# A change to a kernel

A Trainium2 kernel in raw Bass. Each change is traced through the code before it is run; then its result is given, and at the end why.

## The inputs

From the reference program:

~~~python
kernel_name = 'mk_xattn_ffn_d1_seqx_r2_37bf70'
~~~

The reference program's inputs, by name, type and shape:

~~~text
x: float32 [4, 1024, 1024]
ctx_2048: float32 [4, 1024, 1024]
L0_ffn_gate_w: float32 [1024, 32]
L0_ffn_w_gate: float32 [32, 1024, 704]
L0_ffn_w_up: float32 [32, 1024, 704]
L0_ffn_w_down: float32 [32, 704, 1024]
L0_ffn_sw_gate: float32 [1024, 1408]
L0_ffn_sw_up: float32 [1024, 1408]
L0_ffn_sw_down: float32 [1408, 1024]
~~~

## The kernel

This version passes the check below. Parts that the changes do not touch are left out, as marked.

~~~python
from contextlib import ExitStack
import concourse.bass as bass
from concourse import mybir
F32 = mybir.dt.float32
F16 = mybir.dt.float16
I32 = mybir.dt.int32
U32 = mybir.dt.uint32
ALU = mybir.AluOpType
ACT = mybir.ActivationFunctionType
AX = mybir.AxisListType
ds = bass.ds
P = 128
B, S, H = 4, 1024, 1024
E, TOPK, GROUPS, TOPG = 32, 6, 4, 2
M = 704
KH = H // P
KM = -(-M // P)
M_LAST = M - (KM - 1) * P
T = B * S
TT = T // P
BT = S // P
CH = M // 2
FULL = T * TOPK // P
EXTRA = E - 1
SLOT_TILES = FULL + EXTRA + 1
GU_CUTS = ((0, 512), (512, 1024), (1024, 2 * M))
LATE_ROWS = EXTRA + 1 + 3
K_LAST = (KM - 1) * P
assert M_LAST * 2 == P
GU = KH * 2 * M
WCOLS = GU + KM * H
CHUNKS = KH + KM
STAGES = 4
BUF_UNIT = 64
FP8_MAX, ACT_EPS, W_EPS, LN_EPS = 448.0, 1e-4, 1e-6, 1e-5
EXP_MASK = 0x7F800000
FP8_MIN_EXP = 2.0 ** -6
FP8_ROUND = 1.5 * 2.0 ** 20
WSCALE = 256.0
HSCALE = 16.0
FAR = 2.0 ** 20
NEG = -1.0e30
class Chain:
    def __init__(self, engine, sem, base):
        self.engine, self.sem, self.base, self.n = engine, sem, base, 0
    def __call__(self, instruction):
        mark(self, instruction)
        wait_last(self)
def mark(step, instruction):
    step.n += 1
    instruction.then_inc(step.sem, 1)
def wait_last(step):
    if step.n:
        step.engine.wait_ge(step.sem, step.base + step.n)
def build(nc, x, ctx_in, gate_w, w_gate, w_up, w_down, sw_gate, sw_up, sw_down, out):
    x_rows = x.rearrange("b s d -> (b s) d")
    c_rows = ctx_in.rearrange("b s d -> (b s) d")
    o_rows = out.rearrange("b s d -> (b s) d")
    rows_x = nc.dram_tensor("rows_x", (T + SLOT_TILES * P, 2 * H), F16).ap()
    rows_d = nc.dram_tensor("rows_d", (T + SLOT_TILES * P, H), F32).ap()
    cols_x = nc.dram_tensor("cols_x", (T, 2 * H), F16).ap()
    rows_x1 = nc.dram_tensor("rows_x1", (T, H), F32).ap()
    last_row = T + SLOT_TILES * P - 1
    with ExitStack() as stack:
        def sb(name, shape, dt):
            return stack.enter_context(nc.sbuf_tensor(name, shape, dt))
        def psum(name, shape, dt):
            return stack.enter_context(nc.psum_tensor(name, shape, dt))
        def sem(name):
            return stack.enter_context(nc.semaphore(name))
        wts = sb("wts", [P, 2, 2, WCOLS], F16)
# ... lines 72 to 80 left out
        ident = sb("ident", [P, P], F16)
        ident_f = sb("ident_f", [P, P], F32)
        max_rows, max_all = sb("max_rows", [P, P], F32), sb("max_all", [P, P], F32)
        max_one = sb("max_one", [P, 1], F32)
# ... lines 85 to 121 left out
        slot_now = sb("slot_now", [P, 2, TOPK], I32)
        early = wts[:, 1, :, :].rearrange("p a c -> p (a c)")
        at_start = wts[:, 0, :, :].rearrange("p a c -> p (a c)")
        n_ct = 2 * KH * S
        cT = [area[:, 0:n_ct].rearrange("p (a k n) -> p a k n", a=2, k=KH) for area in (at_start, early)]
        xqT = xin[:, :, :].rearrange("p a (k n) -> p a k n", k=KH)
        from_c = sb("from_c", [P, TT, KH], F32)
        def area_rows(area, i):
            return area[:, n_ct + 2 * H * i:n_ct + 2 * H * (i + 1)]
        def pair(area, i):
            return area_rows(area, i).rearrange("p (a d) -> p a d", a=2)
        qin, quant, rnd, deq = ([area_rows(area, i).bitcast(F32) for area in (early, at_start)] for i in range(4))
        q_ctx = area_rows(at_start, 4)[:, 0:H]
        nat_x = pair(early, 4)
        xres, x1b = (area_rows(early, i).bitcast(F32) for i in (5, 6))
        x2nat = pair(early, 7)
        x2f = dout[:, :]
        n_hot = 2 * TT * TOPK * E
        hot, prod = (ap.rearrange("p (t k e) -> p t k e", t=TT, k=TOPK)
                     for ap in (early[:, 0:n_hot // 2], early[:, n_hot:2 * n_hot].bitcast(F32)))
        mask, pre_a, pre_b = (early[:, 2 * n_hot + TT * E * i:2 * n_hot + TT * E * (i + 1)]
                              .rearrange("p (t e) -> p t e", t=TT) for i in range(3))
        place = early[:, 2 * n_hot + TT * E * 3:2 * n_hot + TT * E * 5].bitcast(F32).rearrange("p (t e) -> p t e", t=TT)
        tab_cmp = early[0:1, 6 * H:6 * H + 2 * SLOT_TILES * E].bitcast(F32).rearrange("p (t e) -> p t e", t=SLOT_TILES)
        xsc = [early[:, 2 * H * i:2 * H * (i + 1)] for i in range(2)]
        zeros = early[:, 4 * H:6 * H]
        late = wts[:, 0, :, :].rearrange("p a c -> p (a c)").bitcast(F32)
        gat = [late[:, u * TOPK * H:(u + 1) * TOPK * H].rearrange("p (k d) -> p k d", k=TOPK) for u in range(2)]
        total = [late[:, (2 * TOPK + u) * H:(2 * TOPK + u + 1) * H] for u in range(2)]
        a_rows = [late[:, (2 * TOPK + 2 + u) * H:(2 * TOPK + 3 + u) * H] for u in range(2)]
        ps_t = psum("ps_t", [P, 2, H], F16)
        ps_gu = psum("ps_gu", [P, 4, 512], F32)
        ps_gu_flat = ps_gu[:, :, :].rearrange("p a n -> p (a n)")
        ps_d = psum("ps_d", [P, 2, 512], F32)
        ps_d_flat = ps_d[:, :, :].rearrange("p a n -> p (a n)")
        ps_logits = ps_gu[:, 0, 0:E]
        ps_max = ps_gu[:, 1, 0:2 * P].rearrange("p (a n) -> p a n", a=2)
        ps_t_ctx = ps_gu[:, 2, :].bitcast(F16).rearrange("p (k n) -> p k n", k=KH)
        const_ready, pool_step, gw_in, gw_step, gw_ready = (sem(n) for n in (
            "const_ready", "pool_step", "gw_in", "gw_step", "gw_ready"))
        conv_step, conv_done, weights_ready = (sem(n) for n in ("conv_step", "conv_done", "weights_ready"))
        kinds = ("x", "ctx")
        qin_in, qin_free, rounded, deq_ready = ([sem(f"{n}_{kind}") for kind in kinds]
            for n in ("qin_in", "qin_free", "rounded", "deq_ready"))
        unrounded_x, ctx_high = sem("unrounded_x"), sem("ctx_high")
        nat_high, nat_ready = sem("nat_high"), sem("nat_ready")
        max_turned, max_step, max_spread = (sem(n) for n in ("max_turned", "max_step", "max_spread"))
        xres_in, block_max, block_max_all, ctr_done, ctr_free = (sem(n) for n in (
            "xres_in", "block_max", "block_max_all", "ctr_done", "ctr_free"))
        var_q_ready, std_q_ready, scale_q_ready, norm_q = (sem(n) for n in (
            "var_q_ready", "std_q_ready", "scale_q_ready", "norm_q"))
        var_l_ready, std_l_ready, scale_l_ready, norm_l = (sem(n) for n in (
            "var_l_ready", "std_l_ready", "scale_l_ready", "norm_l"))
        x1_free, x2_high, x2_ready = (sem(n) for n in ("x1_free", "x2_high", "x2_ready"))
        tr_done, tr_free, attn_done, logits_done, logits_free, x1_out, x2_out = (sem(n) for n in (
            "tr_done", "tr_free", "attn_done", "logits_done", "logits_free", "x1_out", "x2_out"))
        ctx_step, mean_step, scale_step, x_step, ln_step, top_step = (sem(n) for n in (
            "ctx_step", "mean_step", "scale_step", "x_step", "ln_step", "top_step"))
        route_step, top_ready, sig_ready, mask_ready, rank_done, rank_used, slots_ready, tables_ready, pad_out = (
            sem(n) for n in ("route_step", "top_ready", "sig_ready", "mask_ready", "rank_done", "rank_used",
                             "slots_ready", "tables_ready", "pad_out"))
        xt_out = sem("xt_out")
        xin_in, xt_in, gu_done, silu_done = (sem(n) for n in ("xin_in", "xt_in", "gu_done", "silu_done"))
        hid_done, hid_high, hid_low, ht_in, down_done, d_free, d_out = (sem(n) for n in (
            "hid_done", "hid_high", "hid_low", "ht_in", "down_done", "d_free", "d_out"))
        act_turn, dve_turn, pool_turn = (sem(n) for n in ("act_turn", "dve_turn", "pool_turn"))
        comb_step, comb_done, o_out = (sem(n) for n in ("comb_step", "comb_done", "o_out"))
        zeros_ready, zeros_out = sem("zeros_ready"), sem("zeros_out")
        stage_in = [sem(f"stage_in{i}") for i in range(STAGES)]
        xsc_in = [sem(f"xsc_in{u}") for u in range(2)]
        scat_out = [sem(f"scat_out{u}") for u in range(2)]
        gat_in = [sem(f"gat_in{u}") for u in range(2)]
        side_in = [sem(f"side_in{u}") for u in range(2)]
        CONSTS = 12
        X, CTX = 0, 1
        LEAD = 3
        CLEAD = BT + 2
        X_SETS = 2 * TT
        N_ALL = TT + FULL
        N_MAX = TT + SLOT_TILES
        assert TT % 2 == 0 and N_ALL % 2 == 0 and N_MAX % 2 == 0
        CTX_STEPS, MEAN_STEPS, X_STEPS, LN_STEPS, TOP_STEPS, COMB_STEPS = 5, 2, 6, 3, 10, 6
        def scale_of_ctx(c, k):
            return from_c[:, ds(c, 1), k:k + 1].rearrange("p a k -> p (a k)")
        def stage_of(o, c):
            return (o * CHUNKS + c) % STAGES
        def loads_of(o, c):
            return sum((g % STAGES) == stage_of(o, c) for g in range(o * CHUNKS + c + 1))
        def set_of_x(i):
            return i if isinstance(i, int) and i < 2 else i * 2 - 2
        def set_of_x2(i):
            return X_SETS - TT + i if isinstance(i, int) and i >= TT - 2 else i * 2 + 3
        pair_loads = [sum(g % STAGES == st for g in range(2 * CHUNKS)) for st in range(STAGES)]
        block = stack.enter_context(nc.Block())
        @block.sync
        def _(sp):
# ... lines 218 to 234 left out
            def load_q(kind, i):
                sp.wait_ge(qin_free[kind], i + 1)
                sp.dma_start(qin[kind], (x_rows, c_rows)[kind][ds(i * P, P), :]).then_inc(qin_in[kind], 16)
            def load_res(i):
                sp.wait_ge(x1_free, i + 1)
                sp.dma_start(xres, x_rows[ds(i * P, P), :]).then_inc(xres_in, 16)
            def store_x1(i):
                sp.wait_ge(x1_free, i + 2)
                sp.dma_start(rows_x1[ds(i * P, P), :], x1b).then_inc(x1_out, 16)
            def store_x2(i):
                sp.wait_ge(x2_ready, i + 2)
                sp.dma_start(rows_x[ds(i * P, P), :], x2nat.rearrange("p a d -> p (a d)")).then_inc(x2_out, 16)
            def store_xt(i):
                sp.wait_ge(tr_free, set_of_x2(i) + 2)
                sp.dma_start(cols_x[ds(i * P, P), :], xT_pair[:, 0, :, :].rearrange("p k n -> p (k n)")).then_inc(xt_out, 16)
            load_q(CTX, 0)
# ... lines 251 to 260 left out
            load_q(CTX, CLEAD)
            def around(i, x=True, ctx=True, cols=True):
                store_x1(i)
                if not isinstance(i, int) or i < TT - 1:
                    load_res(i + 1)
                if x:
                    load_q(X, i + (LEAD + 1))
                if ctx:
                    load_q(CTX, i + (CLEAD + 1))
                store_x2(i)
                if cols:
                    store_xt(i - 1)
# ... lines 273 to 289 left out
            def zero_tile(t):
                sp.dma_start(rows_d[ds((N_ALL + t) * P, P), :], zeros.bitcast(F32)).then_inc(zeros_out, 16)
# ... lines 292 to 313 left out
            def side(i, u):
                sp.dma_start(total[u], rows_x1[ds(i * P, P), :]).then_inc(side_in[u], 16)
                sp.dma_start(a_rows[u], rows_d[ds(i * P, P), :]).then_inc(side_in[u], 16)
            def store_out(i, u):
                sp.wait_ge(comb_done, i + 1)
                sp.dma_start(o_rows[ds(i * P, P), :], total[u]).then_inc(o_out, 16)
# ... lines 320 to 330 left out
        def _(pool):
# ... lines 332 to 337 left out
            g.memset(max_rows[:, :], 0.0).then_inc(const_ready, 1)
            g.memset(ident_f[:, :], 0.0).then_inc(pool_step, 1)
            pool.wait_ge(pool_step, 3)
            g.affine_select(out=ident_f[:, :], in_=ident_f[:, :], compare_op=ALU.not_equal, fill=1.0, base=0,
                            pattern=[[-1, P]], channel_multiplier=1).then_inc(const_ready, 1)
            g.affine_select(out=ident[:, :], in_=ident[:, :], compare_op=ALU.not_equal, fill=1.0, base=0,
# ... lines 344 to 346 left out
            g.iota(iota_e[:, :], pattern=[[1, E]], base=0, channel_multiplier=0,
                   allow_small_or_imprecise_dtypes=True).then_inc(const_ready, 1)
            g.iota(iota_p[:, :], pattern=[[0, 1]], base=0, channel_multiplier=1,
                   allow_small_or_imprecise_dtypes=True).then_inc(const_ready, 1)
            g.iota(iota_t[:, :], pattern=[[1, SLOT_TILES]], base=0, channel_multiplier=0,
                   allow_small_or_imprecise_dtypes=True).then_inc(const_ready, 1)
            g.iota(row_n[:, :], pattern=[[1, LATE_ROWS]], base=N_ALL, channel_multiplier=0,
                   allow_small_or_imprecise_dtypes=True).then_inc(const_ready, 1)
            g.memset(amax[:, :, :], 0.0).then_inc(const_ready, 1)
            for kind in (X, CTX):
                pool.sem_inc(deq_ready[kind], 1)
            pool.sem_inc(x2_ready, 1)
            def split_piece(o, c, buf, pair=0):
                st = stage_of(o, c)
                cols, at = (2 * M, c * 2 * M) if c < KH else (H, GU + (c - KH) * H)
                high, low = wts[:, buf, 0, at:at + cols], wts[:, buf, 1, at:at + cols]
                raw = stage[:, st, 0:cols]
                step = pair * (4 * CHUNKS) + 2 * (o * CHUNKS + c)
                pool.wait_ge(stage_in[st], pair * (32 * pair_loads[st]) + 32 * loads_of(o, c))
                pool.sem_inc(pool_turn, 1)
                g.tensor_scalar(high, raw, WSCALE, 1.0, ALU.mult, ALU.mult).then_inc(conv_step, 1)
                g.tensor_scalar(raw, raw, WSCALE, 1.0, ALU.mult, ALU.mult).then_inc(conv_step, 1)
                pool.wait_ge(conv_step, step + 2)
                g.tensor_tensor(low, raw, high, ALU.subtract).then_inc(conv_done, 1)
            def dequantise_x(i):
                pool.wait_ge(rounded[X], i + 1)
                g.tensor_tensor(quant[X], quant[X], rnd[X], ALU.subtract).then_inc(unrounded_x, 1)
                pool.wait_ge(unrounded_x, i + 1)
                g.tensor_tensor(deq[X].rearrange("p (k n) -> p k n", k=KH),
                                quant[X].rearrange("p (k n) -> p k n", k=KH),
                                from_q[:, X, :].unsqueeze(2).to_broadcast([P, KH, P]),
                                ALU.mult).then_inc(deq_ready[X], 1)
            def unround_ctx(c):
                pool.wait_ge(rounded[CTX], c + 1)
                pool.wait_ge(ctr_done, c + 1)
                pool.sem_inc(pool_turn, 1)
                g.tensor_tensor(q_ctx, quant[CTX], rnd[CTX], ALU.subtract).then_inc(deq_ready[CTX], 1)
            def low_of_nat(i):
                pool.wait_ge(nat_high, i + 1)
                g.tensor_tensor(nat_x[:, 1, :], deq[X], nat_x[:, 0, :], ALU.subtract).then_inc(nat_ready, 1)
            def low_of_x2(i):
                pool.wait_ge(x2_high, i + 1)
                g.tensor_tensor(x2nat[:, 1, :], x2f, x2nat[:, 0, :], ALU.subtract).then_inc(x2_ready, 1)
            def beside(i, ctx=True, x2=True):
                dequantise_x(i + (LEAD - 1))
                low_of_nat(i + (LEAD - 1))
                if x2:
                    low_of_x2(i)
                if ctx:
                    unround_ctx(i + (CLEAD - 1))
            with pool.Fori(0, BT) as c:
                unround_ctx(c)
            dequantise_x(0)
            low_of_nat(0)
            beside(-1, x2=False)
            with pool.Fori(0, TT - CLEAD + 1) as i:
                beside(i)
            for i in range(TT - CLEAD + 1, TT):
                if i < TT - LEAD + 1:
                    beside(i, ctx=False)
                else:
                    low_of_x2(i)
                if i == TT - CLEAD + 1:
                    pool.wait_ge(attn_done, TT - BT)
                    pool.wait_ge(ctr_done, TT + 1)
                split_piece(0, i - (TT - CLEAD + 1), 0)
            for c in range(CLEAD - 1, CHUNKS):
                split_piece(0, c, 0)
            pool.wait_ge(conv_done, CHUNKS)
# ... lines 416 to 420 left out
            def pad_four(q):
                g.tensor_copy(pad_now[:, :], pad_idx[:, ds(q * 4, 4)]).then_inc(pool_step, 1)
                pool.wait_ge(pool_step, q + 5)
                pool.sem_inc(pool_turn, 1)
                for u in range(4):
                    g.indirect_dma_start(
                        out=rows_x, out_offset=bass.IndirectOffsetOnAxis(ap=pad_now[:, u:u + 1], axis=0),
                        in_=zeros, in_offset=None, bounds_check=last_row, oob_is_err=False).then_inc(pad_out, 16)
# ... lines 429 to 469 left out
            def gather(i, u, step):
                g.tensor_copy(slot_now[:, u, :], slot[:, ds(i, 1), :].rearrange("p a k -> p (a k)")
                              ).then_inc(pool_step, 1)
                pool.wait_ge(pool_step, step)
                pool.sem_inc(pool_turn, 1)
                for k in range(TOPK):
                    g.indirect_dma_start(
                        out=gat[u][:, k, :], out_offset=None, in_=rows_d,
                        in_offset=bass.IndirectOffsetOnAxis(ap=slot_now[:, u, k:k + 1], axis=0),
                        bounds_check=last_row, oob_is_err=False).then_inc(gat_in[u], 16)
# ... lines 480 to 482 left out
            with pool.Fori(1, TT // 2) as q:
                for u in range(2):
                    pool.wait_ge(comb_done, q * 2 + (u - 1))
                    gather(q * 2 + u, u, q * 2 + (u + 1 + step0))
        @block.tensor
        def _(pe):
            def transposes(src, to=ps_t):
                for a in range(2):
                    for k in range(KH):
                        last = nc.tensor.transpose(to[:, a, k * P:(k + 1) * P], src[:, a, k * P:(k + 1) * P],
                                                   ident[:, :])
                return last
            def three(dst, high, low, w_high, w_low, first, last):
                n = len(dst)
                for a, (left, right) in enumerate(((high, w_high), (high, w_low), (low, w_high))):
                    for c in range(n):
                        ins = nc.tensor.matmul(dst[c], left, right[c], start=(first and a == 0),
                                               stop=(last and a == 2))
                return ins
            pe.wait_ge(const_ready, CONSTS)
            pe.wait_ge(gw_ready, 1)
            pe.sem_inc(ctr_done, 1)
            def tr(src, t, ready, n):
                pe.wait_ge(ready, n)
                pe.wait_ge(tr_free, t + 1)
                transposes(src).then_inc(tr_done, 1)
            def tr_ctx(c):
                pe.wait_ge(deq_ready[CTX], c + 2)
                pe.wait_ge(ctr_free, c + 1)
                for k in range(KH):
                    last = nc.tensor.transpose(ps_t_ctx[:, k, :], q_ctx[:, k * P:(k + 1) * P], ident[:, :])
                last.then_inc(ctr_done, 1)
            def turn_max(c):
                pe.wait_ge(block_max, c + 1)
                nc.tensor.transpose(ps_max[:, 0, :], max_rows[:, :], ident_f[:, :]).then_inc(max_turned, 1)
            def spread_max(c):
                pe.wait_ge(max_spread, c + 1)
                nc.tensor.transpose(ps_max[:, 1, :], max_all[:, :], ident_f[:, :]).then_inc(block_max_all, 1)
            def tr_q(i):
                tr(nat_x, set_of_x(i), nat_ready, i + 1)
            def tr_x2(i):
                tr(x2nat, set_of_x2(i), x2_ready, i + 2)
            def attend(i, b, x2_too=True):
                pe.wait_ge(tr_free, set_of_x(i) + 2)
                pe.wait_ge(ctr_free, (b + 1) * BT + 1)
                pe.wait_ge(x1_free, i + 1)
                for k in range(KH):
                    if x2_too and k == 3:
                        tr_x2(i - 2)
                    ins = three([ps_d[:, c, :] for c in range(2)], xqT[:, 0, k, :], xqT[:, 1, k, :],
                                [cT[b % 2][:, 0, k, c * 512:(c + 1) * 512] for c in range(2)],
                                [cT[b % 2][:, 1, k, c * 512:(c + 1) * 512] for c in range(2)], k == 0, k == KH - 1)
                ins.then_inc(attn_done, 1)
            def logits(i):
                pe.wait_ge(tr_free, set_of_x2(i) + 2)
                pe.wait_ge(logits_free, i + 1)
                for k in range(KH):
                    ins = three([ps_logits], xT[:, 0, k, :], xT[:, 1, k, :], [gw[:, 0, k * E:(k + 1) * E]],
                                [gw[:, 1, k * E:(k + 1) * E]], k == 0, k == KH - 1)
                ins.then_inc(logits_done, 1)
# ... lines 543 to 551 left out
            tr_q(0)
            def step(i, b, x2=True, ctx=True, ctx_max=True):
                attend(i, b, x2_too=x2)
                if isinstance(i, int) and i == 0:
                    turn_max(BT + 1)
                    spread_max(BT + 1)
                if ctx_max:
                    turn_max(i + CLEAD)
                tr_q(i + 1)
                if x2:
# ... lines 562 to 564 left out
                if ctx_max:
                    spread_max(i + CLEAD)
            step(0, 0, x2=False)
            step(1, 0, x2=False)
            with pe.Fori(2, BT) as i:
                step(i, 0)
            with pe.Fori(BT, 2 * BT) as i:
                step(i, 1)
            with pe.Fori(2 * BT, TT - CLEAD) as i:
                step(i, 2)
            with pe.Fori(TT - CLEAD, 3 * BT) as i:
                step(i, 2, ctx_max=False)
            with pe.Fori(3 * BT, TT - 1) as i:
# ... lines 578 to 585 left out
            for c in range(2):
                nc.tensor.matmul(ps_gu[:, c, :], upper[:, :],
                                 mask[:, c * half:(c + 1) * half, :].rearrange("p t e -> p (t e)"),
                                 start=True, stop=False)
                nc.tensor.matmul(ps_gu[:, c, :], ones[:, :],
                                 pre_b[:, c * half:(c + 1) * half, :].rearrange("p t e -> p (t e)"),
                                 start=False, stop=True)
            nc.tensor.matmul(ps_gu[:, 2, 0:E], ones[:, :], mask[:, TT - 1, :], start=True, stop=False)
            nc.tensor.matmul(ps_gu[:, 2, 0:E], ones[:, :], pre_b[:, TT - 1, :], start=False,
                             stop=True).then_inc(rank_done, 1)
            pe.wait_ge(rank_used, 1)
            def gate_up(n, buf, u):
                for k in range(KH):
                    at = k * 2 * M
                    ins = three([ps_gu_flat[:, a:b] for a, b in GU_CUTS], xT_pair[:, u, k, :],
                                xT_pair[:, u, KH + k, :], [wts[:, buf, 0, at + a:at + b] for a, b in GU_CUTS],
                                [wts[:, buf, 1, at + a:at + b] for a, b in GU_CUTS], k == 0, k == KH - 1)
                ins.then_inc(gu_done, 1)
            def down(n, buf, u):
                outs = [ps_d[:, c, :] for c in range(2)]
                def weights(half, k, rows=P):
                    at = GU + k * H
                    return [wts[0:rows, buf, half, at + c * 512:at + (c + 1) * 512] for c in range(2)]
# ... lines 609 to 612 left out
                for c in range(2):
                    ins = nc.tensor.matmul(outs[c], hT[0:M_LAST, u, KM - 1, :], weights(1, KM - 1, M_LAST)[c],
                                           start=False, stop=True)
                ins.then_inc(down_done, 1)
            def entry_of(n):
                entry = pe.value_load(tile_tab[0:1, ds(n, 1)], min_val=1, max_val=4 * BUF_UNIT - 1)
                return entry & (BUF_UNIT - 1), (entry >> 6) & 1, (entry >> 7) & 1
            def by_buffer(product, n, which, u):
                if isinstance(which, int):
                    product(n, which, u)
                    return
                with pe.If(which < 1):
                    product(n, 0, u)
                with pe.Else():
                    product(n, 1, u)
            def tile(n, u, entry=None, first=False):
                ready, buf, buf_before = entry_of(n) if entry is None else entry
                pe.wait_ge(weights_ready, ready)
                pe.wait_ge(xt_in, n * 16 + 16)
                if not first:
                    pe.wait_ge(hid_done, n)
                by_buffer(gate_up, n, buf, u)
                if not first:
                    pe.wait_ge(ht_in, n * 16)
                    pe.wait_ge(d_free, n)
                    by_buffer(down, n - 1, buf_before, 1 - u)
            def drain_tile(n, buf, u):
                pe.wait_ge(ht_in, n * 16 + 16)
                pe.wait_ge(d_free, n + 1)
                by_buffer(down, n, buf, u)
            tile(0, 0, (1, 0, None), first=True)
            tile(1, 1, (1, 0, 0))
            with pe.Fori(1, TT // 2) as q:
# ... lines 646 to 663 left out
        def _(act):
            a = nc.scalar
            act.sem_inc(tr_free, 1)
            act.sem_inc(norm_l, 1)
            act.sem_inc(d_free, 1)
            act.sem_inc(d_out, 16)
            act.sem_inc(x1_out, 16)
            act.sem_inc(x2_out, 16)
            def take(high, low, ps):
                for half, to in enumerate((high, low)):
                    last = a.activation(to, ps[:, half, :].rearrange("p (k n) -> p k n", k=KH), ACT.Copy)
                return last
            def take_ctx(c, j, b):
                act.wait_ge(ctr_done, c + 2)
                act.sem_inc(act_turn, 1)
                for k in range(KH):
                    last = a.activation(cT[b % 2][:, 0, k, ds(j * P, P)], ps_t_ctx[:, k, :], ACT.Copy, scale=scale_of_ctx(c, k))
                last.then_inc(ctx_high, 1)
            def take_q(i):
                act.wait_ge(tr_done, set_of_x(i) + 1)
                take(xqT[:, 0], xqT[:, 1], ps_t).then_inc(tr_free, 1)
            def take_x2(i):
                act.wait_ge(tr_done, set_of_x2(i) + 1)
                if not isinstance(i, int) or i > 0:
                    act.wait_ge(xt_out, i * 16)
                    act.sem_inc(act_turn, 1)
                take(xT[:, 0], xT[:, 1], ps_t).then_inc(tr_free, 1)
            def high_of_nat(i):
                act.wait_ge(deq_ready[X], i + 2)
                a.activation(nat_x[:, 0, :], deq[X], ACT.Copy).then_inc(nat_high, 1)
            def root_q(i):
                act.wait_ge(var_q_ready, i + 1)
                a.activation(std_q[:, :], var_q[:, :], ACT.Sqrt).then_inc(std_q_ready, 1)
            def normalise_q(i):
                act.wait_ge(scale_q_ready, i + 1)
                a.activation(qin[X], qin[X], ACT.Identity, scale=scale_q[:, :], bias=shift_q[:, :]).then_inc(norm_q, 1)
            def root_l(i):
                act.wait_ge(var_l_ready, i + 1)
                a.activation(std_l[:, :], var_l[:, :], ACT.Sqrt).then_inc(std_l_ready, 1)
            def normalise_l(i):
                act.wait_ge(scale_l_ready, i + 1)
                act.wait_ge(x2_ready, i + 1)
                a.activation(x2f, x1b, ACT.Identity, scale=scale_l[:, :], bias=shift_l[:, :]).then_inc(norm_l, 1)
            def high_of_x2(i):
                act.wait_ge(norm_l, i + 2)
                act.wait_ge(x2_out, i * 16 + 16)
                a.activation(x2nat[:, 0, :], x2f, ACT.Copy).then_inc(x2_high, 1)
            def beside(i, j, b, x2_before=True, take_c=True, take_x=True, high_x=True, norm=True):
                if take_x:
                    take_q(i + 1)
                if take_c:
                    take_ctx(i + BT, j, b)
                root_l(i)
                if norm:
                    root_q(i + LEAD)
                    normalise_q(i + LEAD)
                normalise_l(i)
                if high_x:
                    high_of_nat(i + (LEAD - 1))
                if x2_before:
                    take_x2(i - 1)
                high_of_x2(i)
            with act.Fori(0, BT - 1) as c:
                take_ctx(c, c, 0)
            root_q(0)
            normalise_q(0)
            take_ctx(BT - 1, BT - 1, 0)
            root_q(1)
            normalise_q(1)
            high_of_nat(0)
            take_q(0)
            root_q(2)
            normalise_q(2)
            high_of_nat(1)
            beside(0, 0, 1, x2_before=False)
            for b in range(B - 2):
                with act.Fori(int(b == 0), BT) as j:
                    beside(j + b * BT, j, b + 1)
            with act.Fori(0, BT) as j:
                beside(j + (B - 2) * BT, j, B - 1)
            with act.Fori(TT - BT, TT - LEAD) as i:
                beside(i, None, None, take_c=False)
            beside(TT - 3, None, None, take_c=False, norm=False)
            beside(TT - 2, None, None, take_c=False, norm=False, high_x=False)
            beside(TT - 1, None, None, take_c=False, norm=False, high_x=False, take_x=False)
            take_x2(TT - 1)
            act.wait_ge(top_ready, 1)
            a.activation(top_w[:, :, :], top_w[:, :, :], ACT.Sigmoid, scale=1.0 / WSCALE).then_inc(sig_ready, 1)
            def load_x(n, row):
                act.dma_start(xin[:, :, :].rearrange("p a d -> p (a d)"), rows_x[ds(row, P), :]).then_inc(xin_in, 16)
            def turn_x(n, u):
                act.wait_ge(xin_in, (n - TT) * 16 + 16)
                act.sem_inc(act_turn, 1)
                act.dma_start_transpose(xT_pair[:, u, :, :],
                                        xin[:, :, :].rearrange("p a d -> p (a d)")).then_inc(xt_in, 16)
            def load_t(n, i, u):
                if not isinstance(n, int) or n > 0:
                    act.wait_ge(xt_in, n * 16)
                act.dma_start(xT_pair[:, u, :, :].rearrange("p k n -> p (k n)"),
                              cols_x[ds(i * P, P), :]).then_inc(xt_in, 16)
            def xin_free(n):
                act.wait_ge(xt_in, n * 16 + 16)
            def silu(n):
                a.activation(sil[:, :, :].rearrange("p a c -> p (a c)"), ps_gu_flat[:, 0:M], ACT.Silu, scale=1.0 / WSCALE).then_inc(silu_done, 1)
            def high_of_hidden(n, first=False):
                act.wait_ge(hid_done, n + 1)
                if not first:
                    act.wait_ge(ht_in, n * 16)
                a.activation(hid_hl[:, 0:M], hid[:, :, :].rearrange("p a c -> p (a c)"), ACT.Copy)\
                    .then_inc(hid_high, 1)
            n_tiles = None
            def turn_h(n, u, used=True):
                act.wait_ge(hid_high, n + 1)
                act.wait_ge(hid_low, n + 1)
                if used:
                    act.wait_ge(down_done, n if n is n_tiles else n - 1)
                act.sem_inc(act_turn, 1)
                act.dma_start_transpose(hT[:, u, :, :], hid_hl[:, :]).then_inc(ht_in, 16)
            def store_d(n):
                act.wait_ge(down_done, n + 1)
                act.wait_ge(d_out, n * 16 + 16)
                a.activation(dout[:, :], ps_d_flat, ACT.Copy, scale=1.0 / (WSCALE * HSCALE)).then_inc(d_free, 1)
                act.wait_ge(d_free, n + 2)
                act.dma_start(rows_d[ds(n * P, P), :], dout[:, :]).then_inc(d_out, 16)
            def tile(n, u, next_row=None, next_cols=None, first=False, turn=False, used=True, store=True, fresh=False):
                act.wait_ge(gu_done, n + 1)
                silu(n)
                high_of_hidden(n, first)
                turn_h(n, u, used)
                if next_cols is not None:
                    load_t(n + 2, next_cols, u)
                if turn:
                    turn_x(n + 2, u)
                if next_row is not None:
                    if not fresh:
                        xin_free(n + 2)
                    load_x(n + 3, next_row)
# ... lines 801 to 805 left out
            load_t(1, 1, 1)
            tile(0, 0, next_cols=2, first=True, used=False, store=False)
            tile(1, 1, next_cols=3, used=False)
            with act.Fori(1, TT // 2 - 2) as q:
# ... lines 810 to 814 left out
            for u in range(2):
                act.wait_ge(scat_out[u], 16 * TOPK * TT // 2)
            tile(TT - 3, 1, TT * P, next_cols=TT - 1, fresh=True)
            with act.Fori(TT // 2 - 1, N_ALL // 2 - 2) as q:
                for u in range(2):
                    tile(q * 2 + u, u, (q * 2 + (u + 3)) * P, turn=True)
            tile(N_ALL - 4, 0, (N_ALL - 1) * P, turn=True)
            n_tiles = act.value_load(count_tab[0:1, 0:1], min_val=N_ALL, max_val=N_MAX)
            act.wait_ge(zeros_out, 16 * (EXTRA + 1))
            def late(n, u):
                row = act.value_load(row_tab[0:1, ds(n - (N_ALL - 3), 1)], min_val=0, max_val=N_MAX - 1)
                tile(n, u, row * P, turn=True)
            late(N_ALL - 3, 1)
            late(N_ALL - 2, 0)
# ... lines 829 to 841 left out
        def _(dve):
# ... lines 843 to 845 left out
            def blocks(ap):
                return ap.rearrange("p (k n) -> p k n", k=KH)
            def per_block(ap):
                return ap.unsqueeze(2).to_broadcast([P, KH, P])
# ... lines 850 to 852 left out
            step(v.tensor_copy(gw[:, 0, :], gw_f[:, :]))
            v.tensor_tensor(gw[:, 1, :], gw_f[:, :], gw[:, 0, :], ALU.subtract).then_inc(gw_ready, 1)
            dve.wait_ge(const_ready, CONSTS)
            def x_max(i, step):
                dve.wait_ge(norm_q, i + 1)
                mark(step, v.tensor_reduce(amax[:, X, :], blocks(qin[X]), AX.X, ALU.max, apply_absolute_value=True))
            def ctx_max(c):
                dve.wait_ge(qin_in[CTX], c * 16 + 16)
                v.tensor_reduce(max_rows[:, 0:KH], blocks(qin[CTX]), AX.X, ALU.max, apply_absolute_value=True)\
                    .then_inc(block_max, 1)
            def ctx_spread(c):
                dve.wait_ge(max_turned, c + 1)
                v.tensor_reduce(max_one[:, :], ps_max[:, 0, :], AX.X, ALU.max).then_inc(max_step, 1)
                dve.wait_ge(max_step, c + 1)
                v.tensor_scalar(max_all[:, :], ps_max[:, 0, :], max_one[:, :], None, ALU.max).then_inc(max_spread, 1)
            def ctx_low(c, j, b):
                dve.wait_ge(ctx_high, c + 1)
                dve.sem_inc(dve_turn, 1)
                for k in range(KH):
                    last = v.scalar_tensor_tensor(out=cT[b % 2][:, 1, k, ds(j * P, P)], in0=ps_t_ctx[:, k, :],
                                                  scalar=scale_of_ctx(c, k), in1=cT[b % 2][:, 0, k, ds(j * P, P)],
                                                  op0=ALU.mult, op1=ALU.subtract)
                last.then_inc(ctr_free, 1)
            def quantise(i=None, c=None, choice=iter(())):
                tiles = []
                if i is not None:
                    tiles.append((X, i, Chain(dve, x_step, i * X_STEPS), ACT_EPS, 1.0))
                if c is not None:
                    tiles.append((CTX, c, Chain(dve, ctx_step, c * CTX_STEPS), W_EPS, WSCALE))
                next(choice, None)
                next(choice, None)
                next(choice, None)
                if i is not None:
                    x_max(i, tiles[0][2])
                for kind, n, step, eps, scale in tiles:
                    dve.wait_ge(deq_ready[kind], n + 1)
                    if kind == CTX:
                        dve.wait_ge(block_max_all, n + 1)
                    wait_last(step)
                    found = amax[:, X, :] if kind == X else ps_max[:, 1, 0:KH]
                    mark(step, v.tensor_scalar(safe[:, kind, :], found, eps, None, ALU.max))
                    next(choice, None)
                for kind, n, step, eps, scale in tiles:
                    wait_last(step)
                    factor = from_q[:, X, :] if kind == X else from_c[:, ds(n, 1), :].rearrange("p a k -> p (a k)")
                    v.tensor_scalar(factor, safe[:, kind, :], 1.0 / FP8_MAX, scale, ALU.mult, ALU.mult)
                    mark(step, v.reciprocal(to_q[:, kind, :], safe[:, kind, :]))
                    next(choice, None)
                for kind, n, step, eps, scale in tiles:
                    wait_last(step)
                    mark(step, v.tensor_scalar(to_q[:, kind, :], to_q[:, kind, :], FP8_MAX, None, ALU.mult))
                    next(choice, None)
                for kind, n, step, eps, scale in tiles:
                    wait_last(step)
                    v.tensor_tensor(blocks(quant[kind]), blocks(qin[kind]), per_block(to_q[:, kind, :]), ALU.mult)\
                        .then_inc(qin_free[kind], 1)
                    next(choice, None)
                for kind, n, step, eps, scale in tiles:
                    dve.wait_ge(qin_free[kind], n + 2)
                    mark(step, v.tensor_scalar(rnd[kind].bitcast(I32), quant[kind].bitcast(I32), EXP_MASK, None,
                                                ALU.bitwise_and))
                    next(choice, None)
                for kind, n, step, eps, scale in tiles:
                    wait_last(step)
                    mark(step, v.tensor_scalar(rnd[kind], rnd[kind], FP8_MIN_EXP, FP8_ROUND, ALU.max, ALU.mult))
                    next(choice, None)
                for kind, n, step, eps, scale in tiles:
                    wait_last(step)
                    v.tensor_tensor(quant[kind], quant[kind], rnd[kind], ALU.add).then_inc(rounded[kind], 1)
                    next(choice, None)
                    assert step.n == (X_STEPS, CTX_STEPS)[kind]
                for _ in choice:
                    pass
            def moments(step, src, stats, mv, var, ready):
                v.bn_stats(stats[:, 0:6], src[:, 0:512])
                step(v.bn_stats(stats[:, 6:12], src[:, 512:1024]))
                dve.sem_inc(dve_turn, 1)
                step(v.bn_aggr(mv, stats[:, :]))
                v.tensor_scalar(var, mv[:, 1:2], LN_EPS, None, ALU.add).then_inc(ready, 1)
            def x_moments(i):
                dve.wait_ge(qin_in[X], i * 16 + 16)
                moments(Chain(dve, mean_step, i * MEAN_STEPS), qin[X], stats_q, mv_q[:, :], var_q[:, :], var_q_ready)
            def x_scale(i):
                dve.wait_ge(std_q_ready, i + 1)
                v.reciprocal(scale_q[:, :], std_q[:, :]).then_inc(scale_step, 1)
                dve.wait_ge(scale_step, i + 1)
                v.tensor_scalar(shift_q[:, :], mv_q[:, 0:1], scale_q[:, :], -1.0, ALU.mult,
                                ALU.mult).then_inc(scale_q_ready, 1)
            def residual(i):
                step = Chain(dve, ln_step, i * LN_STEPS)
                dve.wait_ge(attn_done, i + 1)
                dve.wait_ge(xres_in, i * 16 + 16)
                dve.wait_ge(x1_out, i * 16 + 16)
                dve.wait_ge(norm_l, i + 1)
                v.scalar_tensor_tensor(out=x1b, in0=ps_d_flat, scalar=1.0 / WSCALE, in1=xres, op0=ALU.mult,
                                       op1=ALU.add).then_inc(x1_free, 1)
                dve.wait_ge(x1_free, i + 2)
                moments(step, x1b, stats_l, mv_l[:, :], var_l[:, :], var_l_ready)
            def x2_scale(i):
                step = Chain(dve, ln_step, i * LN_STEPS + (LN_STEPS - 1))
                dve.wait_ge(std_l_ready, i + 1)
                step(v.reciprocal(scale_l[:, :], std_l[:, :]))
                v.tensor_scalar(shift_l[:, :], mv_l[:, 0:1], scale_l[:, :], -1.0, ALU.mult,
                                ALU.mult).then_inc(scale_l_ready, 1)
# ... lines 957 to 1000 left out
                yield
                wait_last(step)
                assert step.n == TOP_STEPS
            def choose(i):
                for _ in choosing(i):
                    pass
            def beside(i, x=True, ctx=True, before=True, low=None):
                if ctx:
                    ctx_max(i + CLEAD)
                residual(i)
                if ctx:
                    ctx_spread(i + CLEAD)
                if x:
                    x_moments(i + LEAD)
                x2_scale(i)
                if x:
                    x_scale(i + LEAD)
                if low is not None:
                    ctx_low(i + BT, *low)
                if x:
                    quantise(i + LEAD, i + CLEAD if ctx else None, choosing(i - 2) if before else iter(()))
                else:
                    choose(i - 2)
            ctx_max(0)
            ctx_spread(0)
# ... lines 1026 to 1029 left out
                quantise(c=c)
                ctx_low(c - 1, c - 1, 0)
            x_moments(0)
            x_scale(0)
            quantise(0)
            ctx_low(BT - 1, BT - 1, 0)
            for i in (1, 2):
                ctx_max(i + (CLEAD - LEAD))
                x_moments(i)
                ctx_spread(i + (CLEAD - LEAD))
                x_scale(i)
                quantise(i, i + (CLEAD - LEAD))
            beside(0, before=False, low=(0, 1))
            beside(1, before=False, low=(1, 1))
            with dve.Fori(2, BT) as i:
                beside(i, low=(i, 1))
            with dve.Fori(BT, 2 * BT) as i:
                beside(i, low=(i - BT, 2))
            with dve.Fori(2 * BT, TT - CLEAD) as i:
                beside(i, low=(i - 2 * BT, 3))
            with dve.Fori(TT - CLEAD, 3 * BT) as i:
                beside(i, ctx=False, low=(i - 2 * BT, 3))
            with dve.Fori(TT - BT, TT - LEAD) as i:
                beside(i, ctx=False)
            with dve.Fori(TT - LEAD, TT - 1) as i:
                beside(i, x=False, ctx=False)
            beside(TT - 1, x=False, ctx=False)
            choose(TT - 2)
            choose(TT - 1)
            def hidden(n):
                dve.wait_ge(silu_done, n + 1)
                v.scalar_tensor_tensor(out=hid[:, :, :].rearrange("p a c -> p (a c)"), in0=ps_gu_flat[:, M:2 * M],
                                       scalar=HSCALE / WSCALE, in1=sil[:, :, :].rearrange("p a c -> p (a c)"), op0=ALU.mult, op1=ALU.mult).then_inc(hid_done, 1)
            def low_of_hidden(n):
                dve.wait_ge(hid_high, n + 1)
                flat = hid[:, :, :].rearrange("p a c -> p (a c)")
                v.tensor_tensor(hid_hl[:, M:M + M_LAST], flat[:, K_LAST:], hid_hl[:, K_LAST:M], ALU.subtract)
                v.tensor_tensor(hid_hl[:, M + M_LAST:], flat[:, 0:K_LAST], hid_hl[:, 0:K_LAST],
                                ALU.subtract).then_inc(hid_low, 1)
            def tile(n, before=None):
                hidden(n)
                low_of_hidden(n)
                if before is not None:
                    take_down(*before)
                    combine(*before)
            def take_down(i, u, pair):
                dve.wait_ge(down_done, n_tiles + (i + 1))
                dve.wait_ge(side_in[u], pair * 32 + 32)
                v.scalar_tensor_tensor(out=total[u], in0=ps_d_flat, scalar=1.0 / (WSCALE * HSCALE), in1=total[u],
                                       op0=ALU.mult, op1=ALU.add).then_inc(d_free, 1)
            def combine(i, u, pair):
                step = Chain(dve, comb_step, i * COMB_STEPS)
                dve.wait_ge(d_free, n_tiles + (i + 2))
                step(v.tensor_tensor(total[u], total[u], a_rows[u], ALU.add))
                dve.wait_ge(gat_in[u], pair * (16 * TOPK) + 16 * TOPK)
                for k in range(TOPK):
                    ins = v.scalar_tensor_tensor(
# ... lines 1087 to 1098 left out
            for k in range(TOPK):
                last = v.tensor_tensor(hot[:, :, k, :], top_idx[:, :, k:k + 1].to_broadcast([P, TT, E]),
                                       iota_e[:, :].unsqueeze(1).to_broadcast([P, TT, E]), ALU.is_equal)
            step(last)
            step(v.tensor_tensor(mask, hot[:, :, 0, :], hot[:, :, 1, :], ALU.add))
            for k in range(2, TOPK):
# ... lines 1105 to 1188 left out
_INS = ["x", "ctx_2048", "L0_ffn_gate_w", "L0_ffn_w_gate", "L0_ffn_w_up", "L0_ffn_w_down", "L0_ffn_sw_gate",
        "L0_ffn_sw_up", "L0_ffn_sw_down"]
def kernel(**inputs):
# ... lines 1192 to 1196 left out
    for name in _INS:
        a = _np.ascontiguousarray(inputs[name])
        arrays[f"in_{name}"] = a
        args.append(nc.dram_tensor(f"in_{name}", a.shape, mybir.dt.from_np(a.dtype), kind="ExternalInput").ap())
    out = nc.dram_tensor("out_0", (B, S, H), F32, kind="ExternalOutput").ap()
# ... lines 1202 to 1205 left out
~~~

## The check

Each version is built for the chip and then run in the instruction-level simulator with its race detector on. The run must end, and the outputs must be finite and agree with the reference within bounds. A version can fail by a data race, a semaphore race, a deadlock, NaN or inf, wrong values, a read of memory that it has not written, or a refusal by the build. The simulator fills memory that was never written with NaN and refuses most reads of bytes that still belong to an earlier tile.

## Change 1, to the kernel above

~~~diff
--- before.py
+++ after.py
@@ -132,7 +132,6 @@
             return area_rows(area, i).rearrange("p (a d) -> p a d", a=2)
         qin, quant, rnd, deq = ([area_rows(area, i).bitcast(F32) for area in (early, at_start)] for i in range(4))
         q_ctx = area_rows(at_start, 4)[:, 0:H]
-        nat_x = pair(early, 4)
         xres, x1b = (area_rows(early, i).bitcast(F32) for i in (5, 6))
         x2nat = pair(early, 7)
         x2f = dout[:, :]
@@ -157,6 +156,7 @@
         ps_logits = ps_gu[:, 0, 0:E]
         ps_max = ps_gu[:, 1, 0:2 * P].rearrange("p (a n) -> p a n", a=2)
         ps_t_ctx = ps_gu[:, 2, :].bitcast(F16).rearrange("p (k n) -> p k n", k=KH)
+        ps_t_x = ps_t[:, :, :].rearrange("p a d -> p (a d)").bitcast(F32).rearrange("p (k n) -> p k n", k=KH)
         const_ready, pool_step, gw_in, gw_step, gw_ready = (sem(n) for n in (
             "const_ready", "pool_step", "gw_in", "gw_step", "gw_ready"))
         conv_step, conv_done, weights_ready = (sem(n) for n in ("conv_step", "conv_done", "weights_ready"))
@@ -164,7 +164,7 @@
         qin_in, qin_free, rounded, deq_ready = ([sem(f"{n}_{kind}") for kind in kinds]
             for n in ("qin_in", "qin_free", "rounded", "deq_ready"))
         unrounded_x, ctx_high = sem("unrounded_x"), sem("ctx_high")
-        nat_high, nat_ready = sem("nat_high"), sem("nat_ready")
+        q_high = sem("q_high")
         max_turned, max_step, max_spread = (sem(n) for n in ("max_turned", "max_step", "max_spread"))
         xres_in, block_max, block_max_all, ctr_done, ctr_free = (sem(n) for n in (
             "xres_in", "block_max", "block_max_all", "ctr_done", "ctr_free"))
@@ -372,6 +372,8 @@
                 pool.wait_ge(rounded[X], i + 1)
                 g.tensor_tensor(quant[X], quant[X], rnd[X], ALU.subtract).then_inc(unrounded_x, 1)
                 pool.wait_ge(unrounded_x, i + 1)
+                if not isinstance(i, int) or i > 0:
+                    pool.wait_ge(tr_done, set_of_x(i - 1) + 1)
                 g.tensor_tensor(deq[X].rearrange("p (k n) -> p k n", k=KH),
                                 quant[X].rearrange("p (k n) -> p k n", k=KH),
                                 from_q[:, X, :].unsqueeze(2).to_broadcast([P, KH, P]),
@@ -381,15 +383,11 @@
                 pool.wait_ge(ctr_done, c + 1)
                 pool.sem_inc(pool_turn, 1)
                 g.tensor_tensor(q_ctx, quant[CTX], rnd[CTX], ALU.subtract).then_inc(deq_ready[CTX], 1)
-            def low_of_nat(i):
-                pool.wait_ge(nat_high, i + 1)
-                g.tensor_tensor(nat_x[:, 1, :], deq[X], nat_x[:, 0, :], ALU.subtract).then_inc(nat_ready, 1)
             def low_of_x2(i):
                 pool.wait_ge(x2_high, i + 1)
                 g.tensor_tensor(x2nat[:, 1, :], x2f, x2nat[:, 0, :], ALU.subtract).then_inc(x2_ready, 1)
             def beside(i, ctx=True, x2=True):
                 dequantise_x(i + (LEAD - 1))
-                low_of_nat(i + (LEAD - 1))
                 if x2:
                     low_of_x2(i)
                 if ctx:
@@ -397,7 +395,6 @@
             with pool.Fori(0, BT) as c:
                 unround_ctx(c)
             dequantise_x(0)
-            low_of_nat(0)
             beside(-1, x2=False)
             with pool.Fori(0, TT - CLEAD + 1) as i:
                 beside(i)
@@ -519,7 +516,11 @@
                 pe.wait_ge(max_spread, c + 1)
                 nc.tensor.transpose(ps_max[:, 1, :], max_all[:, :], ident_f[:, :]).then_inc(block_max_all, 1)
             def tr_q(i):
-                tr(nat_x, set_of_x(i), nat_ready, i + 1)
+                pe.wait_ge(deq_ready[X], i + 2)
+                pe.wait_ge(tr_free, set_of_x(i) + 1)
+                for k in range(KH):
+                    last = nc.tensor.transpose(ps_t_x[:, k, :], deq[X][:, k * P:(k + 1) * P], ident_f[:, :])
+                last.then_inc(tr_done, 1)
             def tr_x2(i):
                 tr(x2nat, set_of_x2(i), x2_ready, i + 2)
             def attend(i, b, x2_too=True):
@@ -681,16 +682,13 @@
                 last.then_inc(ctx_high, 1)
             def take_q(i):
                 act.wait_ge(tr_done, set_of_x(i) + 1)
-                take(xqT[:, 0], xqT[:, 1], ps_t).then_inc(tr_free, 1)
+                a.activation(xqT[:, 0], ps_t_x, ACT.Copy).then_inc(q_high, 1)
             def take_x2(i):
                 act.wait_ge(tr_done, set_of_x2(i) + 1)
                 if not isinstance(i, int) or i > 0:
                     act.wait_ge(xt_out, i * 16)
                     act.sem_inc(act_turn, 1)
                 take(xT[:, 0], xT[:, 1], ps_t).then_inc(tr_free, 1)
-            def high_of_nat(i):
-                act.wait_ge(deq_ready[X], i + 2)
-                a.activation(nat_x[:, 0, :], deq[X], ACT.Copy).then_inc(nat_high, 1)
             def root_q(i):
                 act.wait_ge(var_q_ready, i + 1)
                 a.activation(std_q[:, :], var_q[:, :], ACT.Sqrt).then_inc(std_q_ready, 1)
@@ -708,7 +706,7 @@
                 act.wait_ge(norm_l, i + 2)
                 act.wait_ge(x2_out, i * 16 + 16)
                 a.activation(x2nat[:, 0, :], x2f, ACT.Copy).then_inc(x2_high, 1)
-            def beside(i, j, b, x2_before=True, take_c=True, take_x=True, high_x=True, norm=True):
+            def beside(i, j, b, x2_before=True, take_c=True, take_x=True, norm=True):
                 if take_x:
                     take_q(i + 1)
                 if take_c:
@@ -718,8 +716,6 @@
                     root_q(i + LEAD)
                     normalise_q(i + LEAD)
                 normalise_l(i)
-                if high_x:
-                    high_of_nat(i + (LEAD - 1))
                 if x2_before:
                     take_x2(i - 1)
                 high_of_x2(i)
@@ -730,11 +726,9 @@
             take_ctx(BT - 1, BT - 1, 0)
             root_q(1)
             normalise_q(1)
-            high_of_nat(0)
             take_q(0)
             root_q(2)
             normalise_q(2)
-            high_of_nat(1)
             beside(0, 0, 1, x2_before=False)
             for b in range(B - 2):
                 with act.Fori(int(b == 0), BT) as j:
@@ -744,8 +738,8 @@
             with act.Fori(TT - BT, TT - LEAD) as i:
                 beside(i, None, None, take_c=False)
             beside(TT - 3, None, None, take_c=False, norm=False)
-            beside(TT - 2, None, None, take_c=False, norm=False, high_x=False)
-            beside(TT - 1, None, None, take_c=False, norm=False, high_x=False, take_x=False)
+            beside(TT - 2, None, None, take_c=False, norm=False)
+            beside(TT - 1, None, None, take_c=False, norm=False, take_x=False)
             take_x2(TT - 1)
             act.wait_ge(top_ready, 1)
             a.activation(top_w[:, :, :], top_w[:, :, :], ACT.Sigmoid, scale=1.0 / WSCALE).then_inc(sig_ready, 1)
@@ -873,6 +867,9 @@
                                                   scalar=scale_of_ctx(c, k), in1=cT[b % 2][:, 0, k, ds(j * P, P)],
                                                   op0=ALU.mult, op1=ALU.subtract)
                 last.then_inc(ctr_free, 1)
+            def low_of_q(i):
+                dve.wait_ge(q_high, i + 1)
+                v.tensor_tensor(xqT[:, 1], ps_t_x, xqT[:, 0], ALU.subtract).then_inc(tr_free, 1)
             def quantise(i=None, c=None, choice=iter(())):
                 tiles = []
                 if i is not None:
@@ -1010,6 +1007,8 @@
                 residual(i)
                 if ctx:
                     ctx_spread(i + CLEAD)
+                if not isinstance(i, int) or i < TT - 1:
+                    low_of_q(i + 1)
                 if x:
                     x_moments(i + LEAD)
                 x2_scale(i)
@@ -1039,6 +1038,8 @@
                 ctx_spread(i + (CLEAD - LEAD))
                 x_scale(i)
                 quantise(i, i + (CLEAD - LEAD))
+                if i == 1:
+                    low_of_q(0)
             beside(0, before=False, low=(0, 1))
             beside(1, before=False, low=(1, 1))
             with dve.Fori(2, BT) as i:
~~~

### Trace

1. Hunks in order.
 - `nat_x` is removed (`early` row area 4).
 - `ps_t_x` is added: an F32 view `[P, 8, 128]` of `ps_t`.
 - `nat_high` and `nat_ready` go; `q_high` comes.
 - Pool `dequantise_x` gains `pool.wait_ge(tr_done, set_of_x(i - 1) + 1)` for nonzero `i`.
 - Pool `low_of_nat` and its calls go.
 - PE `tr_q` waits on `deq_ready[X]` and `tr_free`, then makes eight F32 transposes of `deq[X]` with `ident_f`.
 - ACT `take_q` writes only `xqT[:, 0]` and increments `q_high`; `high_of_nat` and its flags go.
 - DVE gains `low_of_q`, which writes `xqT[:, 1]` and increments `tr_free`. It is called in `beside` and once after `quantise(1, ...)`.

2. Legality and space. `ps_t` is 2 x 1024 x 2 B = 4096 B per partition, or two banks. `ps_t_x` is 8 x 128 x 4 B = 4096 B, and each transpose writes 512 B, so no output crosses a bank. Input, identity and output are all F32, and the Trainium skill says that a transpose writes the input dtype uncast. `low_of_q` reads one PSUM tensor (`ps_t_x`) and one SBUF tensor (`xqT[:, 0]`), within the limit of one PSUM input per VectorE instruction, and its F16 output is in SBUF. `ident_f` is covered by `pe.wait_ge(const_ready, CONSTS)`. No SBUF is added.

3. Is `tr_free` now a semaphore race, with ACT and DVE both incrementing it? ACT starts it at 1. Set 0 is x tile 0, freed by DVE after `q_high`, which ACT raised after its start increment. Set 1 is x(1), set 2 is x(2), set 3 is x2(0), set 4 is x(3). PE issues set t only after `pe.wait_ge(tr_free, ... + 1)`, so the increment for set t follows those of all earlier sets through `tr_done`. The two engines' increments form one chain. This closes.

4. PSUM reads and `xqT`. ACT reads `ps_t_x`, then DVE waits `q_high >= i + 1` before reading it, so the two never share a bank at once. PE rewrites `ps_t` only after DVE's increment. `tr_q(i + 1)` stands after `attend(i)` on PE, and the Trainium skill states that matmuls complete in program order. Hence `take_q(i + 1)` overwrites `xqT` after attend(i) has read it. `attend` waits `tr_free >= set_of_x(i) + 2`, which now covers both halves.

5. Deadlock at the start? `dequantise_x(1)` waits `tr_done >= set_of_x(0) + 1 = 1`, met by `tr_q(0)`, which needs `deq_ready[X] >= 2` from `dequantise_x(0)`. ACT `take_q(0)` follows `normalise_q(1)`, whose scale DVE gives before `quantise(1, ...)`. Then DVE `low_of_q(0)` raises `tr_free` to 2 and lets `attend(0)` go. `quantise(2, ...)` waits `deq_ready[X] >= 3`, given by `dequantise_x(1)`. No cycle appears.
 Middle trip i = 10: `low_of_q(11)` needs set 20, whose transposes need `tr_free >= 21`; the set before it is x2(8) = 19, taken by ACT in `beside(9)`. `tr_x2(9)`, set 21, inside `attend(11)`, needs `tr_free >= 22`, given by `low_of_q(11)`. This advances. At the end `low_of_q(TT - 1)` runs in `beside(TT - 2)`, and `beside(TT - 1)` skips it by `i < TT - 1`.

6. Who now protects `deq[X]`? It is one buffer. Formerly its readers were `high_of_nat` and Pool's own `low_of_nat`; now PE reads it in `tr_q`. The new wait must make the write of tile n follow the transposes of tile n - 1. The helper is `return i if isinstance(i, int) and i < 2 else i * 2 - 2`. True sets are x(0)=0, x(1)=1, x(2)=2, x(3)=4.
 Calls: `dequantise_x(0)` has no wait, and `beside(-1, x2=False)` calls `dequantise_x(1)` with an int, waiting for 1, correct.
 Next comes `with pool.Fori(0, TT - CLEAD + 1) as i: beside(i)`. Its first trip is tile 2, with a loop variable that is not a Python int. `set_of_x(i + 2 - 1)` takes the formula: for the value 1 it gives 1 * 2 - 2 = 0. The wait is `tr_done >= 1`, whereas x(1) is set 1 and needs `tr_done >= 2`.
 Second trip, tile 3: set_of_x(2) = 2, wait 3, right. Middle trip, tile 12: set_of_x(11) = 20, wait 21, right. Last tile 31: set_of_x(30) = 58, wait 59, right. Only tile 2 is short by one. PE and ACT peel their trips for tile 1 (`step(0, 0, x2=False)`, `beside(0, 0, 1, ...)`); Pool does not peel its trip for tile 2.

7. Does something else order `tr_q(1)` before the write of tile 2? Pool waits `rounded[X] >= 3`, from DVE `quantise(2, BT + 1)`. That waits `deq_ready[X] >= 3` (write of tile 1, not its read) and `block_max_all >= BT + 2`. The latter comes from `spread_max(BT + 1)`, which stands in PE `step(0, ...)` before `tr_q(i + 1)`, so it says nothing of the transposes of tile 1. `unround_ctx(BT)`, before tile 2 on Pool, waits `rounded[CTX]` and `ctr_done` only, both earlier.
 The reverse direction is worse: before `tr_q(1)` PE does `turn_max(CLEAD)`, waiting `block_max >= CLEAD + 1`. That increment is `ctx_max(CLEAD)` in DVE `beside(0, ...)`, issued after `quantise(2, ...)`. So `tr_q(1)` becomes ready about when Pool is released to overwrite `deq[X]`.
 `tr_q(1)` itself waits `deq_ready[X] >= 3`, already met by tile 1, and nothing keeps it from meeting tile 2. The PE read and the Pool write of the same bytes are unordered.

8. Could a deferral through `quant[X]` help? The first subtraction of tile 2 raises `unrounded_x` to 3, and Pool then waits only for that count and `tr_done >= 1`. Neither involves tile 1's transposes.
 The left-out parts of `step` and PE lines 543 to 551 come after `tr_q(i + 1)` or before `tr_q(0)`.

9. Weighing. Shapes, PSUM sharing, the `tr_free` chain and progress hold. The one fault is the Pool wait of the first loop trip: `tr_done >= 1` where 2 is needed. It leaves the write of `deq[X]` for tile 2 unordered with the transposes of tile 1 on every schedule. Wrong attention values may follow, but the race detector should meet the unordered access first. The forecast is a data race on `deq[X]`.

Verdict before the run: it fails with a data race (chance of passing: 4 in 100).

### Result

The version failed with a data race.

~~~text
RaceCondition: Single-core race (core 0)
WRITE(wts) without proper synchronization with prior op READ(wts) which is PE instruction #142, but this WRITE is only synchronized with PE instructions through #140.
Prior Instruction I-1810 :  PE Matmult wait:S[tr_free]>=2 out=[dt.float32@ps_t_set:[[1024, 128], [1, 128]]] in=[dt.float32@ident_f_set:[[128, 128], [1, 128]], dt.float32@wts_set+28672:[[34816, 128], [1, 128]]] start_tensor_calc=True stop_tensor_calc=True is_transpose=True tile_size=(128, 128) tile_position=(0, 0) 
Current Instruction I-886 :  PL TensorTensor wait:S[tr_done]>=R[Pool_tmp_883] out=[dt.float32@wts_set+28672:[[34816, 128], [1, 1024]]] in=[dt.float32@wts_set+26624:[[34816, 128], [1, 1024]], dt.float32@from_q_set:[[16, 128], [1, 8], [0, 128]]] op=AluOpType.mult  update:S[deq_ready_x]++1
~~~

## Trying a fix

Steps 6 and 7 found it. The READ, with `tr_free>=2`, opens `tr_q(1)`; the Pool WRITE `I-886` is the loop's `deq[X]` multiply, both at `wts_set+28672`. On trip 0 `set_of_x(i - 1)` yields 0, so `tr_done` is awaited to 1 where 2 is needed. Peeling that trip supplies set 1.

~~~diff
--- before.py
+++ after.py
@@ -397,5 +397,6 @@
             dequantise_x(0)
             beside(-1, x2=False)
-            with pool.Fori(0, TT - CLEAD + 1) as i:
+            beside(0)
+            with pool.Fori(1, TT - CLEAD + 1) as i:
                 beside(i)
             for i in range(TT - CLEAD + 1, TT):
~~~

With a Python 0, `dequantise_x(2)` awaits `tr_done >= 2`, after all transposes of tile 1; the loop then starts at tile 3, where the formula is right. The risk is a deadlock: `tr_q(1)` needs `ctx_max(CLEAD)`, which follows `quantise(2, ...)`, and that needs only `dequantise_x(1)` and `unround_ctx(BT)`, both earlier on Pool. No cycle results, and trip counts stay the same. A hidden fault in left-out lines is the remaining doubt. Chance of passing: 88 in 100.

The patched version passed the check.

The pass bears out the peeled trip and shows no deadlock in the simulator; the patched version was not run on a chip. It cures the fault: the wait now names set 1, as later waits name theirs, and no needed overlap is lost. PE and ACT already peel theirs. Two statements need correcting. "needs only `dequantise_x(1)` and `unround_ctx(BT)`" omits `norm_q` and `block_max_all`, the latter from `spread_max(BT + 1)`, also before `turn_max(CLEAD)`. "trip counts stay the same" holds for calls; the loop has one trip fewer.

## Why change 1 failed

The deciding rule comes from the code's arithmetic: the variable of this hardware loop is no Python int, so `set_of_x` skips its `i < 2` case. In the passing kernel Pool waited on `nat_high` for ACT's read of `deq[X]` and made the other read itself.

On a chip the engines synchronise only through semaphores, as the Trainium skill states, so tile 1 could be transposed from tile 2's data; not run.

The trace in hindsight. The forecast was right, by the true cause. Steps 6 and 7 decided it, and both hold: the first found the short wait, the second that no other edge covers `tr_q(1)`. The patched version's pass supports, in the simulator only, steps 2 to 5 on the F32 transposes, the `tr_free` chain and progress. Step 8's remark on left-out PE lines rested only on their position, which the message does not contradict.

To carry over. When a wait uses an index helper with a special case for small Python ints, evaluate it at the first trips of every hardware loop that calls it, since a loop variable can take the general formula. Do this above all when a buffer's reader moves to another engine.
